# A change to a kernel

A Trainium2 kernel in Tile. Each change is traced through the code before it is run; then its result is given, and at the end why.

## The inputs

From the reference program:

~~~python
kernel_name = 'mk_adaln_ffn_d1_seqx_r4_6cd185'
~~~

The reference program's inputs, by name, type and shape:

~~~text
x: float32 [64, 64, 1024]
itok_B_0_15: int32 [64]
L0_cond_weights: float32 [16, 64, 64]
L0_ffn_qweight: int32 [1024, 768]
L0_ffn_weight_scale: float32 [1024, 1]
L0_ffn_weight_zero_point: float32 [1024, 1]
L0_ffn_bias: float32 [1024]
~~~

## The kernel

This version passes the check below.

~~~python
from contextlib import ExitStack
import concourse.bass as bass
import concourse.tile as tile
from concourse import mybir
from concourse.bass import ds, ts
from concourse._compat import with_exitstack
F32 = mybir.dt.float32
F16 = mybir.dt.float16
BF = mybir.dt.bfloat16
I32 = mybir.dt.int32
U16 = mybir.dt.uint16
AF = mybir.ActivationFunctionType
ALU = mybir.AluOpType
AX = mybir.AxisListType
QMID = 32.0
SUMS = 2.0**-13
LARGEST = 4.0
LEAST = 2.0**-100
EXPONENT = 0x7F800000
@with_exitstack
def adaln_ffn(ctx: ExitStack, tc: tile.TileContext, x, cond, cw, qw, ws, wz, bias, out):
    nc = tc.nc
    B, C, T = x.shape
    _, NK, D = cw.shape
    N = qw.shape[2]
    P = 128
    NP = B // 2
    NG = NP // 2
    KT = T // P
    LO, HI = slice(0, C), slice(C, P)
    WARM = 36
    WARM_2 = 50
    xf = x.rearrange("(i j) c t -> (j c) i t", j=2)
    of = out.rearrange("(i j) c t -> (j c) i t", j=2)
    const = ctx.enter_context(tc.tile_pool(name="const", bufs=1))
    xp = ctx.enter_context(tc.tile_pool(name="xp", bufs=6))
    ap = ctx.enter_context(tc.tile_pool(name="ap", bufs=2))
    hp = ctx.enter_context(tc.tile_pool(name="hp", bufs=2))
    sp = ctx.enter_context(tc.tile_pool(name="sp", bufs=4))
    qp = ctx.enter_context(tc.tile_pool(name="qp", bufs=3))
    ps_h = ctx.enter_context(tc.tile_pool(name="ps_h", bufs=1, space=bass.MemoryType.PSUM))
    ps_o = ctx.enter_context(tc.tile_pool(name="ps_o", bufs=2, space=bass.MemoryType.PSUM))
    ps_s = ctx.enter_context(tc.tile_pool(name="ps_s", bufs=2, space=bass.MemoryType.PSUM))
    ctx.enter_context(tc.manual_schedule())
    ctx.enter_context(nc.allow_low_precision("bounds of magnitudes alone"))
    xts = {}
    def load_pair(p):
        g, i = divmod(p, 2)
        if i == 0:
            xts[g] = xp.tile([P, 2, T], F32, name="xt")
        nc.sync.dma_start(xts[g][:, i, :], xf[:, p, :])
    def load_x(g):
        xts[g] = xp.tile([P, 2, T], F32, name="xt")
        nc.sync.dma_start(xts[g], xf[:, 2 * g : 2 * g + 2, :])
    NW = qw.shape[1] // P
    qrs = {}
    def load_q(w):
        qrs[w] = qp.tile([P, N], U16, name="qr", bufs=NW)
        nc.sync.dma_start(qrs[w], qw[0, ts(w, P), :])
    w32 = const.tile([P, NK, D], F32, name="w32")
    cb = const.tile([P, B], I32, name="cb")
    zsb = const.tile([P, N], F32, name="zsb")
    scb = const.tile([P, N], F32, name="scb")
    bib = const.tile([P, N], F32, name="bib")
    nc.scalar.dma_start(w32[LO], cw)
    nc.sync.dma_start(w32[HI], cw)
    load_pair(0)
    load_q(0)
    load_q(1)
    nc.sync.dma_start(cb, cond.partition_broadcast(P))
    load_pair(1)
    load_q(2)
    load_q(3)
    one = const.tile([P, 2], F32, name="one")
    nc.vector.memset(one, 0.0)
    nc.scalar.activation(one, one, AF.Copy, bias=1.0)
    ones = const.tile([P, P], BF, name="ones")
    nc.gpsimd.memset(ones, 0.0)
    for h in (LO, HI):
        nc.gpsimd.memset(ones[h, h], SUMS)
    spread = const.tile([NK, P], F32, name="spread")
    nc.gpsimd.memset(spread, LARGEST)
    off = const.tile([P, P], I32, name="off")
    nc.gpsimd.iota(off, pattern=[[1, P]], base=0, channel_multiplier=-1)
    eye = const.tile([P, P], F32, name="eye")
    nc.vector.tensor_scalar(eye, off, 0, None, ALU.is_equal)
    kio = const.tile([P, NK], I32, name="kio")
    nc.gpsimd.iota(kio, pattern=[[1, NK]], base=0, channel_multiplier=0)
    def powers(sums, up, down, pool):
        at_least = pool.tile([P, sums.shape[1]], F32, name="at_least")
        nc.vector.tensor_scalar(at_least, sums, LEAST, None, ALU.max)
        nc.vector.tensor_scalar(
            down.bitcast(I32), at_least.bitcast(I32), EXPONENT, EXPONENT, ALU.bitwise_and, ALU.bitwise_xor
        )
        nc.vector.tensor_scalar(up.bitcast(I32), at_least.bitcast(I32), EXPONENT, None, ALU.bitwise_and)
    qT = const.tile([P, KT, N], F16, name="qT")
    qis = {}
    def unpack(kt):
        qis[kt] = qp.tile([P, N], U16, name="qi")
        if kt in (2, 3):
            nc.vector.tensor_scalar(qis[kt], qrs[kt - 2], 6, 63, ALU.logical_shift_right, ALU.bitwise_and)
        else:
            nc.vector.tensor_scalar(qis[kt], qrs[kt if kt < 2 else kt - 2], 63, None, ALU.bitwise_and)
    def centre(kt, eng):
        if eng is nc.scalar:
            nc.scalar.activation(qT[:, kt, :], qis[kt], AF.Copy, bias=-QMID)
        else:
            eng.tensor_scalar(qT[:, kt, :], qis[kt], 1.0, -QMID, ALU.mult, ALU.add)
    tab = const.tile([P, NK, 2, D], F16, name="tab")
    wup = const.tile([P, NK], F32, name="wup")
    wdn = const.tile([P, NK], F32, name="wdn")
    wsc = const.tile([P, NK, D], F32, name="wsc")
    wmx = const.tile([P, NK], F32, name="wmx")
    tmp = {}
    def weights_largest():
        nc.vector.tensor_reduce(wmx, w32, AX.X, ALU.max, apply_absolute_value=True)
    def weights_turn():
        pt = ps_s.tile([NK, P], F32, name="pt", tag="s")
        nc.tensor.matmul(pt, lhsT=wmx, rhs=eye, start=True, stop=True)
        tmp["pt"] = pt
    def weights_diagonal():
        most = const.tile([NK, 1], F32, name="most")
        nc.vector.tensor_reduce(most, tmp["pt"], AX.X, ALU.max)
        diag = const.tile([NK, NK], F32, name="diag")
        nc.vector.tensor_scalar(diag, eye[0:NK, 0:NK], most[:, 0:1], None, ALU.mult)
        tmp["diag"] = diag
    def weights_bounds():
        pw = ps_s.tile([P, NK], F32, name="pw", tag="s")
        nc.tensor.matmul(pw, lhsT=spread, rhs=tmp["diag"], start=True, stop=True)
        tmp["pw"] = pw
    def weights_powers():
        powers(tmp["pw"], wup, wdn, const)
    def weights_scaled():
        nc.vector.tensor_tensor(wsc, w32, wdn.unsqueeze(2).to_broadcast([P, NK, D]), ALU.mult)
    def weights_high():
        nc.scalar.copy(tab[:, :, 0, :], wsc)
    def weights_low():
        nc.vector.tensor_tensor(tab[:, :, 1, :], wsc, tab[:, :, 0, :], ALU.subtract)
    cp = const.tile([P, NP], I32, name="cp")
    wupb = const.tile([P, NP], F32, name="wupb")
    hot = const.tile([P, NP, NK], F32, name="hot")
    def weights_of_pairs():
        cbv = cb.rearrange("p (i j) -> p i j", j=2)
        for j, h in enumerate((LO, HI)):
            nc.vector.tensor_copy(cp[h], cbv[h, :, j])
        nc.vector.tensor_tensor(
            hot, cp.unsqueeze(2).to_broadcast([P, NP, NK]), kio.unsqueeze(1).to_broadcast([P, NP, NK]), ALU.is_equal
        )
        nc.vector.tensor_tensor(hot, hot, wup.unsqueeze(1).to_broadcast([P, NP, NK]), ALU.mult)
        nc.vector.tensor_reduce(wupb, hot, AX.X, ALU.add)
    wsts = {}
    def select(g):
        for p in (2 * g, 2 * g + 1):
            wst = sp.tile([P, 2, 2, D], F16, name="wst")
            for j in range(2):
                k = nc.gpsimd.value_load(cb[0:1, 2 * p + j : 2 * p + j + 1], min_val=0, max_val=NK - 1)
                nc.gpsimd.tensor_copy(wst[:, :, j, :], tab[:, ds(k, 1), :, :].rearrange("p o a d -> p (o a) d"))
            wsts[p] = wst
    st = {}
    BOTH = slice(0, 2)
    def magnitudes(g, i):
        if i == 0:
            st[g] = {
                "l1": sp.tile([P, 2], BF, name="l1"),
                "xs": sp.tile([P, 2], F32, name="xs"),
                "up": sp.tile([P, 2], F32, name="up"),
                "down": sp.tile([P, 2], F32, name="down"),
                "hf": ap.tile([P, 2, T], F16, name="hf"),
                "lf": ap.tile([P, 2, T], F16, name="lf"),
                "xa": ap.tile([P, 2, 2, T], F16, name="xa"),
            }
        junk = ap.tile([P, T], BF, name="junk", bufs=1)
        nc.scalar.activation(junk, xts[g][:, i, :], AF.Abs, accum_out=st[g]["l1"][:, i : i + 1])
    def bounds(g, sl=BOTH):
        pl = ps_s.tile([P, 2], F32, name="pl", tag="s")
        nc.tensor.matmul(pl[:, sl], lhsT=ones, rhs=st[g]["l1"][:, sl], start=True, stop=True)
        st[g]["pl"] = pl
    def scales(g, sl=BOTH):
        powers(st[g]["pl"][:, sl], st[g]["up"][:, sl], st[g]["down"][:, sl], sp)
    def unscales(g):
        st[g]["u"] = sp.tile([P, 2], F32, name="u")
        nc.vector.scalar_tensor_tensor(
            st[g]["u"], st[g]["up"], 0.25, wupb[:, 2 * g : 2 * g + 2], ALU.mult, ALU.mult
        )
    ALL = slice(0, T)
    HALVES = [slice(0, T // 2), slice(T // 2, T)]
    def split_1(g, i, ts_=ALL, sums=None):
        nc.scalar.activation(
            st[g]["hf"][:, i, ts_],
            xts[g][:, i, ts_],
            AF.Copy,
            scale=st[g]["down"][:, i : i + 1],
            accum_out=st[g]["xs"][:, i : i + 1] if sums is None else sums,
        )
    def split_2(g, i, ts_=ALL):
        nc.vector.scalar_tensor_tensor(
            st[g]["lf"][:, i, ts_],
            xts[g][:, i, ts_],
            st[g]["down"][:, i : i + 1],
            st[g]["hf"][:, i, ts_],
            ALU.mult,
            ALU.subtract,
        )
    def stack_high(g, sl=BOTH, ts_=ALL):
        hf, xa = st[g]["hf"], st[g]["xa"]
        nc.sync.dma_start(xa[LO, sl, 0, ts_], hf[LO, sl, ts_])
        nc.sync.dma_start(xa[HI, sl, 1, ts_], hf[HI, sl, ts_])
    def stack_low(g, sl=BOTH, ts_=ALL):
        lf, xa = st[g]["lf"], st[g]["xa"]
        nc.sync.dma_start(xa[HI, sl, 0, ts_], lf[LO, sl, ts_])
        nc.sync.dma_start(xa[LO, sl, 1, ts_], lf[HI, sl, ts_])
    def split_sums(g):
        xs = st[g]["xs"]
        xh = sp.tile([P, 2, 2], F16, name="xh")
        for j, (h, o) in enumerate(((LO, HI), (HI, LO))):
            nc.scalar.copy(xh[h, :, j], xs[h, :])
            for i in range(2):
                s = slice(i, i + 1)
                nc.scalar.activation(xh[o, s, j], xh[h, s, j], AF.Identity, bias=xs[h, s], scale=-1.0)
        st[g]["xh"] = xh
    def feature_sums(g):
        xh = st[g]["xh"]
        pu = ps_s.tile([P, 2, 2], F32, name="pu", tag="s")
        for i in range(2):
            for a in range(2):
                nc.tensor.matmul(
                    pu[:, i, :],
                    lhsT=wsts[2 * g + i][:, a].rearrange("p j d -> p (j d)"),
                    rhs=xh[:, i, :],
                    start=(a == 0),
                    stop=(a == 1),
                )
        st[g]["pu"] = pu
    def unscale_sums(g):
        hs = sp.tile([P, 2], F32, name="hs")
        for j, h in enumerate((LO, HI)):
            nc.vector.tensor_tensor(hs[h, :], st[g]["pu"][h, :, j], st[g]["u"][h, :], ALU.mult)
        st[g]["hs"] = hs
    hs_pair = {}
    def stage1(p):
        g, i = divmod(p, 2)
        ph = ps_h.tile([P, KT, 2, D], F32, name="ph")
        for kt in range(KT):
            for j in range(2):
                for a in range(2):
                    nc.tensor.matmul(
                        ph[:, kt, j, :],
                        lhsT=st[g]["xa"][:, i, j, ts(kt, P)],
                        rhs=wsts[p][:, a, j, :],
                        start=(a == 0),
                        stop=(a == 1),
                    )
        return ph.rearrange("p k j d -> p k (j d)")
    def stage1_high(p, ph, kts=slice(0, KT)):
        if p not in hs_pair:
            hs_pair[p] = [hp.tile([P, KT, P], F16, name="hh"), hp.tile([P, KT, P], F16, name="hl")]
        nc.scalar.copy(hs_pair[p][0][:, kts, :], ph[:, kts, :])
    def stage1_low(p, ph, kts=slice(0, KT)):
        hh, hl = hs_pair[p]
        nc.vector.tensor_tensor(hl[:, kts, :], ph[:, kts, :], hh[:, kts, :], ALU.subtract)
    pos = {}
    def products(po, p, kts, ks, cols, at):
        for kt in kts:
            for k in ks:
                for c, a in zip(cols, at):
                    nc.tensor.matmul(
                        po[:, a],
                        lhsT=hs_pair[p][k][:, kt, :],
                        rhs=qT[:, kt, c],
                        start=(kt == 0 and k == 0),
                        stop=(kt == KT - 1 and k == 1),
                    )
    BANKS = [slice(0, 512), slice(512, N)]
    def stage2_tiles(p, kts, ks=range(2)):
        if p not in pos:
            pos[p] = ps_o.tile([P, N], F32, name="po", tag="po")
        products(pos[p], p, kts, ks, BANKS, BANKS)
    def stage2(p):
        pos[p] = ps_o.tile([P, N], F32, name="po", tag="po")
        for c in BANKS:
            products(pos[p], p, range(KT), range(2), [c], [c])
    def add_bias(p):
        g, i = divmod(p, 2)
        xt = xts[g][:, i, :]
        nc.gpsimd.tensor_tensor(xt, xt, bib, ALU.add)
    def zero_points(p):
        g, i = divmod(p, 2)
        zt = ap.tile([P, N], F32, name="zt")
        nc.scalar.activation(zt, zsb, AF.Copy, scale=st[g]["hs"][:, i : i + 1])
        xt = xts[g][:, i, :]
        nc.gpsimd.tensor_tensor(xt, xt, zt, ALU.add)
    def scale_out(p, cols=slice(0, N), po=None):
        g, i = divmod(p, 2)
        po = pos[p][:, cols] if po is None else po
        nc.vector.scalar_tensor_tensor(po, po, st[g]["u"][:, i : i + 1], scb[:, cols], ALU.mult, ALU.mult)
    def accumulate(p, cols=slice(0, N), po=None):
        g, i = divmod(p, 2)
        po = pos[p][:, cols] if po is None else po
        nc.vector.tensor_tensor(xts[g][:, i, cols], po, xts[g][:, i, cols], ALU.add)
    def store(p, cols=slice(0, N)):
        g, i = divmod(p, 2)
        nc.sync.dma_start(of[:, p, cols], xts[g][:, i, cols])
    pc = ps_s.tile([P, P], F32, name="pc", tag="s")
    FIRST, SECOND = slice(0, 1), slice(1, 2)
    LOWER, UPPER = slice(0, KT // 2), slice(KT // 2, KT)
    def warm(n):
        for _ in range(n):
            nc.tensor.matmul(pc, lhsT=ones, rhs=ones, start=True, stop=True)
    warm(WARM)
    weights_largest()
    weights_turn()
    magnitudes(0, 0)
    weights_diagonal()
    warm(8)
    weights_bounds()
    bounds(0, FIRST)
    scales(0, FIRST)
    weights_powers()
    weights_scaled()
    halves = sp.tile([P, 2], F32, name="halves")
    for n, c in enumerate(HALVES):
        split_1(0, 0, c, halves[:, n : n + 1])
        stack_high(0, FIRST, c)
    weights_high()
    for c in HALVES:
        split_2(0, 0, c)
        stack_low(0, FIRST, c)
    nc.scalar.activation(st[0]["xs"][:, 0:1], halves[:, 0:1], AF.Identity, bias=halves[:, 1:2])
    weights_low()
    select(0)
    for w in range(4, NW):
        load_q(w)
    load_pair(2)
    magnitudes(0, 1)
    pc = ps_s.tile([P, P], F32, name="pc", tag="s")
    warm(WARM_2)
    bounds(0, SECOND)
    scales(0, SECOND)
    split_1(0, 1)
    stack_high(0, SECOND)
    for kt in range(2):
        unpack(kt)
        centre(kt, nc.vector)
    warm(8)
    ph = stage1(0)
    unpack(2)
    centre(2, nc.vector)
    unpack(3)
    stage1_high(0, ph, LOWER)
    stage1_low(0, ph, LOWER)
    stage1_high(0, ph, UPPER)
    centre(3, nc.vector)
    stage1_low(0, ph, UPPER)
    split_2(0, 1)
    stack_low(0, SECOND)
    load_pair(3)
    nc.sync.dma_start(scb, ws.rearrange("n o -> (n o)").partition_broadcast(P))
    nc.sync.dma_start(bib, bias.partition_broadcast(P))
    nc.sync.dma_start(zsb, wz.rearrange("n o -> (n o)").partition_broadcast(P))
    load_x(2)
    unpack(4)
    centre(4, nc.scalar)
    unpack(5)
    centre(5, nc.scalar)
    unpack(6)
    centre(6, nc.vector)
    unpack(7)
    centre(7, nc.vector)
    magnitudes(1, 0)
    stage2_tiles(0, range(0, 4), [0])
    stage2_tiles(0, range(0, 4), [1])
    stage2_tiles(0, range(4, 7))
    ph = stage1(1)
    split_sums(0)
    stage1_high(1, ph, LOWER)
    stage1_high(1, ph, UPPER)
    weights_of_pairs()
    stage1_low(1, ph, LOWER)
    stage1_low(1, ph, UPPER)
    unscales(0)
    magnitudes(1, 1)
    stage2_tiles(0, range(7, KT))
    bounds(1)
    feature_sums(0)
    scales(1)
    unscales(1)
    unscale_sums(0)
    for i in range(2):
        split_1(1, i)
        split_2(1, i)
        s = slice(i, i + 1)
        stack_high(1, s)
        stack_low(1, s)
    add_bias(0)
    add_bias(1)
    select(1)
    split_sums(1)
    load_x(3)
    nc.scalar.activation(zsb, zsb, AF.Copy, bias=QMID, scale=-1.0)
    nc.gpsimd.tensor_tensor(zsb, zsb, scb, ALU.mult)
    magnitudes(2, 0)
    magnitudes(2, 1)
    def window(p):
        g, i = divmod(p, 2)
        late = p == 1
        if late:
            stage2_tiles(1, range(0, 4))
        if p + 1 < NP:
            ph = stage1(p + 1)
        if i == 1 and g + 2 < NG:
            bounds(g + 2)
        if i == 1 and g + 1 < NG:
            feature_sums(g + 1)
        scale_out(p - 1)
        if i == 1 and g + 2 < NG:
            scales(g + 2)
            unscales(g + 2)
        if i == 1 and g + 1 < NG:
            unscale_sums(g + 1)
        if p + 1 < NP:
            stage1_high(p + 1, ph)
        accumulate(p - 1)
        if p > 2:
            store(p - 1)
        if p + 1 < NP:
            stage1_low(p + 1, ph)
        if i == 0:
            if g + 3 < NG:
                load_x(g + 3)
            if g + 1 < NG:
                split_sums(g + 1)
            if g + 2 < NG:
                magnitudes(g + 2, 0)
                magnitudes(g + 2, 1)
            if g + 1 < NG:
                add_bias(p + 2)
                add_bias(p + 3)
            if g + 2 < NG:
                select(g + 2)
        else:
            if g + 2 < NG:
                for n in range(2):
                    split_1(g + 2, n)
                    split_2(g + 2, n)
                stack_high(g + 2)
                stack_low(g + 2)
            if late:
                for n in range(2):
                    add_bias(2 + n)
                zero_points(0)
                zero_points(1)
                store(0)
            if g + 1 < NG:
                zero_points(p + 1)
                zero_points(p + 2)
            if late:
                select(2)
        if late:
            stage2_tiles(1, range(4, KT))
        elif p < NP - 1:
            stage2(p)
        if p == 2:
            store(1)
    for p in range(1, NP):
        window(p)
    p = NP - 1
    for cols, pool, tag in ((slice(0, 512), ps_o, "po"), (slice(512, 768), ps_h, "ph"), (slice(768, N), ps_o, "po")):
        po = pool.tile([P, cols.stop - cols.start], F32, name="pe", tag=tag)
        products(po, p, range(KT), range(2), [cols], [slice(0, cols.stop - cols.start)])
        scale_out(p, cols, po)
        accumulate(p, cols, po)
        store(p, cols)
_FIELDS = 4
def _by_field(a):
    return a.reshape(*a.shape[:-1], -1, _FIELDS).swapaxes(-1, -2).reshape(a.shape)
def _by_feature(a):
    return a.reshape(*a.shape[:-1], _FIELDS, -1).swapaxes(-1, -2).reshape(a.shape)
def _words(a):
    halves = a.astype("<i4", copy=False).reshape(len(a), -1, 3).view("<u2").reshape(len(a), -1, 3, 2)
    return _by_field(halves.transpose(3, 2, 1, 0).reshape(2, -1, len(a)))
_LAYOUTS = {
    "x": _by_field,
    "itok_B_0_15": lambda a: a,
    "L0_cond_weights": lambda a: a.transpose(1, 0, 2),
    "L0_ffn_qweight": _words,
    "L0_ffn_weight_scale": lambda a: _by_field(a[:, 0])[:, None],
    "L0_ffn_weight_zero_point": lambda a: _by_field(a[:, 0])[:, None],
    "L0_ffn_bias": _by_field,
}
_OUTS = [((64, 64, 1024), "float32")]
def kernel(**inputs):
    import numpy as _np
    import concourse.bacc as _bacc
    import concourse.tile as _tile
    from concourse import mybir as _mybir
    from concourse.bass_utils import run_bass_kernel_spmd as _run
    nc = _bacc.Bacc("TRN2", target_bir_lowering=False, num_devices=1)
    arrays, args = {}, []
    for name, layout in _LAYOUTS.items():
        a = _np.ascontiguousarray(layout(_np.ascontiguousarray(inputs[name])))
        arrays[f"in_{name}_dram"] = a
        args.append(nc.dram_tensor(f"in_{name}_dram", a.shape, _mybir.dt.from_np(a.dtype), kind="ExternalInput").ap())
    for i, (shape, dtype) in enumerate(_OUTS):
        dt = _mybir.dt.from_np(_np.dtype(dtype))
        args.append(nc.dram_tensor(f"out_{i}_dram", shape, dt, kind="ExternalOutput").ap())
    with _tile.TileContext(nc) as tc:
        adaln_ffn(tc, *args)
    r = _run(nc, [arrays], core_ids=[0])
    got = tuple(_np.ascontiguousarray(_by_feature(_np.asarray(r.results[0][f"out_{i}_dram"]))) for i in range(len(_OUTS)))
    return got[0]
~~~

## The check

Each version is built for the chip and then run in the instruction-level simulator with its race detector on. The run must end, and the outputs must be finite and agree with the reference within bounds. A version can fail by a data race, a semaphore race, a deadlock, NaN or inf, wrong values, a read of memory that it has not written, or a refusal by the build. The simulator fills memory that was never written with NaN and refuses most reads of bytes that still belong to an earlier tile. Tile gives a tile its slot at its first write; tiles of one tag take their slots in the order in which the code first writes them, while other ready work may be reordered; a deadlock over slots is found when the kernel is built.

## Change 1, to the kernel above

~~~diff
--- before.py
+++ after.py
@@ -28,12 +28,11 @@
     NG = NP // 2
     KT = T // P
     LO, HI = slice(0, C), slice(C, P)
-    WARM = 36
-    WARM_2 = 50
+    WARM = 46
     xf = x.rearrange("(i j) c t -> (j c) i t", j=2)
     of = out.rearrange("(i j) c t -> (j c) i t", j=2)
     const = ctx.enter_context(tc.tile_pool(name="const", bufs=1))
-    xp = ctx.enter_context(tc.tile_pool(name="xp", bufs=6))
+    xp = ctx.enter_context(tc.tile_pool(name="xp", bufs=7))
     ap = ctx.enter_context(tc.tile_pool(name="ap", bufs=2))
     hp = ctx.enter_context(tc.tile_pool(name="hp", bufs=2))
     sp = ctx.enter_context(tc.tile_pool(name="sp", bufs=4))
@@ -60,39 +59,51 @@
     w32 = const.tile([P, NK, D], F32, name="w32")
     cb = const.tile([P, B], I32, name="cb")
     zsb = const.tile([P, N], F32, name="zsb")
+    zsc = const.tile([P, N], F32, name="zsc")
     scb = const.tile([P, N], F32, name="scb")
     bib = const.tile([P, N], F32, name="bib")
-    nc.scalar.dma_start(w32[LO], cw)
-    nc.sync.dma_start(w32[HI], cw)
+    nc.scalar.dma_start(cb, cond.partition_broadcast(P))
+    nc.sync.dma_start(w32[LO], cw)
+    nc.scalar.dma_start(w32[HI], cw)
     load_pair(0)
     load_q(0)
     load_q(1)
-    nc.sync.dma_start(cb, cond.partition_broadcast(P))
     load_pair(1)
-    load_q(2)
-    load_q(3)
+    for w in range(2, NW):
+        load_q(w)
+    load_pair(2)
+    load_pair(3)
+    nc.sync.dma_start(scb, ws.rearrange("n o -> (n o)").partition_broadcast(P))
+    nc.sync.dma_start(zsb, wz.rearrange("n o -> (n o)").partition_broadcast(P))
+    dummy = const.tile([P, P], BF, name="dummy")
+    nc.vector.memset(dummy, 1.0)
     one = const.tile([P, 2], F32, name="one")
     nc.vector.memset(one, 0.0)
     nc.scalar.activation(one, one, AF.Copy, bias=1.0)
+    wbd = const.tile([P, 2, P], F32, name="wbd")
+    nc.gpsimd.memset(wbd, 0.0)
     ones = const.tile([P, P], BF, name="ones")
     nc.gpsimd.memset(ones, 0.0)
     for h in (LO, HI):
         nc.gpsimd.memset(ones[h, h], SUMS)
+    all_ones = const.tile([P, P], BF, name="all_ones")
+    nc.gpsimd.memset(all_ones, SUMS)
+    half = const.tile([P, 2], F32, name="half")
+    nc.gpsimd.memset(half, 0.0)
+    for j, h in enumerate((LO, HI)):
+        nc.gpsimd.memset(half[h, j : j + 1], 1.0)
     spread = const.tile([NK, P], F32, name="spread")
     nc.gpsimd.memset(spread, LARGEST)
     off = const.tile([P, P], I32, name="off")
     nc.gpsimd.iota(off, pattern=[[1, P]], base=0, channel_multiplier=-1)
     eye = const.tile([P, P], F32, name="eye")
     nc.vector.tensor_scalar(eye, off, 0, None, ALU.is_equal)
-    kio = const.tile([P, NK], I32, name="kio")
-    nc.gpsimd.iota(kio, pattern=[[1, NK]], base=0, channel_multiplier=0)
-    def powers(sums, up, down, pool):
-        at_least = pool.tile([P, sums.shape[1]], F32, name="at_least")
-        nc.vector.tensor_scalar(at_least, sums, LEAST, None, ALU.max)
+    def powers(sums, up, down):
+        nc.vector.tensor_scalar(sums, sums, LEAST, None, ALU.max)
         nc.vector.tensor_scalar(
-            down.bitcast(I32), at_least.bitcast(I32), EXPONENT, EXPONENT, ALU.bitwise_and, ALU.bitwise_xor
+            down.bitcast(I32), sums.bitcast(I32), EXPONENT, EXPONENT, ALU.bitwise_and, ALU.bitwise_xor
         )
-        nc.vector.tensor_scalar(up.bitcast(I32), at_least.bitcast(I32), EXPONENT, None, ALU.bitwise_and)
+        nc.vector.tensor_scalar(up.bitcast(I32), sums.bitcast(I32), EXPONENT, None, ALU.bitwise_and)
     qT = const.tile([P, KT, N], F16, name="qT")
     qis = {}
     def unpack(kt):
@@ -129,39 +140,34 @@
         nc.tensor.matmul(pw, lhsT=spread, rhs=tmp["diag"], start=True, stop=True)
         tmp["pw"] = pw
     def weights_powers():
-        powers(tmp["pw"], wup, wdn, const)
+        powers(tmp["pw"], wup, wdn)
     def weights_scaled():
         nc.vector.tensor_tensor(wsc, w32, wdn.unsqueeze(2).to_broadcast([P, NK, D]), ALU.mult)
     def weights_high():
         nc.scalar.copy(tab[:, :, 0, :], wsc)
     def weights_low():
         nc.vector.tensor_tensor(tab[:, :, 1, :], wsc, tab[:, :, 0, :], ALU.subtract)
-    cp = const.tile([P, NP], I32, name="cp")
-    wupb = const.tile([P, NP], F32, name="wupb")
-    hot = const.tile([P, NP, NK], F32, name="hot")
-    def weights_of_pairs():
-        cbv = cb.rearrange("p (i j) -> p i j", j=2)
+    wsts, wugs = {}, {}
+    def select_pair(p):
+        g, i = divmod(p, 2)
+        if i == 0:
+            wsts[g] = sp.tile([P, 2, 2, 2, D], F16, name="wst")
+            wugs[g] = sp.tile([P, 2], F32, name="wug")
         for j, h in enumerate((LO, HI)):
-            nc.vector.tensor_copy(cp[h], cbv[h, :, j])
-        nc.vector.tensor_tensor(
-            hot, cp.unsqueeze(2).to_broadcast([P, NP, NK]), kio.unsqueeze(1).to_broadcast([P, NP, NK]), ALU.is_equal
-        )
-        nc.vector.tensor_tensor(hot, hot, wup.unsqueeze(1).to_broadcast([P, NP, NK]), ALU.mult)
-        nc.vector.tensor_reduce(wupb, hot, AX.X, ALU.add)
-    wsts = {}
+            k = nc.gpsimd.value_load(cb[0:1, 2 * p + j : 2 * p + j + 1], min_val=0, max_val=NK - 1)
+            nc.gpsimd.tensor_copy(wsts[g][:, i, :, j, :], tab[:, ds(k, 1), :, :].rearrange("p o a d -> p (o a) d"))
+            nc.gpsimd.tensor_copy(wugs[g][h, i : i + 1], wup[h, ds(k, 1)])
     def select(g):
         for p in (2 * g, 2 * g + 1):
-            wst = sp.tile([P, 2, 2, D], F16, name="wst")
-            for j in range(2):
-                k = nc.gpsimd.value_load(cb[0:1, 2 * p + j : 2 * p + j + 1], min_val=0, max_val=NK - 1)
-                nc.gpsimd.tensor_copy(wst[:, :, j, :], tab[:, ds(k, 1), :, :].rearrange("p o a d -> p (o a) d"))
-            wsts[p] = wst
+            select_pair(p)
     st = {}
     BOTH = slice(0, 2)
     def magnitudes(g, i):
-        if i == 0:
+        if g not in st:
             st[g] = {
                 "l1": sp.tile([P, 2], BF, name="l1"),
+                "u": sp.tile([P, 2], F32, name="u"),
+                "hs": sp.tile([P, 2], F32, name="hs"),
                 "xs": sp.tile([P, 2], F32, name="xs"),
                 "up": sp.tile([P, 2], F32, name="up"),
                 "down": sp.tile([P, 2], F32, name="down"),
@@ -176,12 +182,13 @@
         nc.tensor.matmul(pl[:, sl], lhsT=ones, rhs=st[g]["l1"][:, sl], start=True, stop=True)
         st[g]["pl"] = pl
     def scales(g, sl=BOTH):
-        powers(st[g]["pl"][:, sl], st[g]["up"][:, sl], st[g]["down"][:, sl], sp)
+        powers(st[g]["pl"][:, sl], st[g]["up"][:, sl], st[g]["down"][:, sl])
     def unscales(g):
-        st[g]["u"] = sp.tile([P, 2], F32, name="u")
-        nc.vector.scalar_tensor_tensor(
-            st[g]["u"], st[g]["up"], 0.25, wupb[:, 2 * g : 2 * g + 2], ALU.mult, ALU.mult
-        )
+        nc.vector.scalar_tensor_tensor(st[g]["u"], st[g]["up"], 0.25, wugs[g], ALU.mult, ALU.mult)
+    def scales_in_full(g):
+        pl = st[g]["pl"]
+        powers(pl, pl, st[g]["down"])
+        nc.vector.scalar_tensor_tensor(st[g]["u"], pl, 0.25, wugs[g], ALU.mult, ALU.mult)
     ALL = slice(0, T)
     HALVES = [slice(0, T // 2), slice(T // 2, T)]
     def split_1(g, i, ts_=ALL, sums=None):
@@ -225,17 +232,82 @@
             for a in range(2):
                 nc.tensor.matmul(
                     pu[:, i, :],
-                    lhsT=wsts[2 * g + i][:, a].rearrange("p j d -> p (j d)"),
+                    lhsT=wsts[g][:, i, a].rearrange("p j d -> p (j d)"),
                     rhs=xh[:, i, :],
                     start=(a == 0),
                     stop=(a == 1),
                 )
         st[g]["pu"] = pu
     def unscale_sums(g):
-        hs = sp.tile([P, 2], F32, name="hs")
         for j, h in enumerate((LO, HI)):
-            nc.vector.tensor_tensor(hs[h, :], st[g]["pu"][h, :, j], st[g]["u"][h, :], ALU.mult)
-        st[g]["hs"] = hs
+            nc.vector.tensor_tensor(st[g]["hs"][h, :], st[g]["pu"][h, :, j], st[g]["u"][h, :], ALU.mult)
+    xm = const.tile([P, 2], F32, name="xm")
+    wm = const.tile([P, 2], F32, name="wm")
+    pb = const.tile([P, 2, 2], BF, name="pb")
+    updown = const.tile([P, 2, 2, 2], F32, name="updown")
+    def early_select():
+        ks = []
+        for p in range(2):
+            for j, h in enumerate((LO, HI)):
+                k = nc.gpsimd.value_load(cb[0:1, 2 * p + j : 2 * p + j + 1], min_val=0, max_val=NK - 1)
+                nc.gpsimd.tensor_copy(wbd[h, p, h], w32[h, ds(k, 1), :].rearrange("p o d -> p (o d)"))
+                ks.append((p, h, k))
+        for p, h, k in ks:
+            nc.gpsimd.tensor_copy(wm[h, p : p + 1], wmx[h, ds(k, 1)])
+    def early_sums(p):
+        if 0 not in st:
+            st[0] = {n: const.tile([P, 2], F32, name=n + "0") for n in ("xs", "u", "hs")}
+        junk = ap.tile([P, T], BF, name="junk", bufs=1)
+        nc.scalar.activation(junk, xts[0][:, p, :], AF.Copy, accum_out=st[0]["xs"][:, p : p + 1])
+    def early_largest(p):
+        nc.vector.tensor_reduce(xm[:, p : p + 1], xts[0][:, p, :], AX.X, ALU.max, apply_absolute_value=True)
+    def early_rows(p):
+        nc.vector.tensor_scalar(pb[:, p, :], half, xm[:, p : p + 1], wm[:, p : p + 1], ALU.mult, ALU.mult)
+    def early_bounds(p):
+        pl = ps_s.tile([P, 2], F32, name="pl", tag="s")
+        nc.tensor.matmul(pl, lhsT=all_ones, rhs=pb[:, p, :], start=True, stop=True)
+        tmp["pl"] = pl
+    def early_scales(p):
+        powers(tmp["pl"], updown[:, p, 0, :], updown[:, p, 1, :])
+    def early_unscales(p):
+        for j, h in enumerate((LO, HI)):
+            nc.vector.tensor_scalar(st[0]["u"][h, p : p + 1], updown[h, p, 0, j : j + 1], 0.5, None, ALU.mult)
+    def early_stage1(p, ph):
+        for kt in range(KT):
+            nc.tensor.matmul(
+                ph[:, kt, :, :], lhsT=xts[0][:, p, ts(kt, P)], rhs=wbd[:, p, :], start=True, stop=True
+            )
+    def early_high(p, ph, kts):
+        if p not in hs_pair:
+            hs_pair[p] = [hp.tile([P, KT, P], F16, name="hh"), hp.tile([P, KT, P], F16, name="hl")]
+        for j, h in enumerate((LO, HI)):
+            nc.scalar.activation(
+                hs_pair[p][0][:, kts, h], ph[:, kts, j, :], AF.Copy, scale=updown[:, p, 1, j : j + 1]
+            )
+    def early_low(p, ph, kts):
+        hh, hl = hs_pair[p]
+        for j, h in enumerate((LO, HI)):
+            nc.vector.scalar_tensor_tensor(
+                hl[:, kts, h], ph[:, kts, j, :], updown[:, p, 1, j : j + 1], hh[:, kts, h], ALU.mult, ALU.subtract
+            )
+    def early_feature_sums(p):
+        s = slice(p, p + 1)
+        pu = ps_s.tile([P, 1], F32, name="pu", tag="s")
+        nc.tensor.matmul(pu, lhsT=wbd[:, p, :], rhs=st[0]["xs"][:, s], start=True, stop=True)
+        nc.vector.tensor_copy(st[0]["hs"][:, s], pu)
+    def early_zero_points(p):
+        zt = ap.tile([P, N], F32, name="zt")
+        nc.scalar.activation(zt, zsb, AF.Copy, scale=st[0]["hs"][:, p : p + 1])
+        tmp["zt", p] = zt
+    def early_out(p):
+        nc.vector.scalar_tensor_tensor(
+            pos[p], pos[p], st[0]["u"][:, p : p + 1], tmp["zt", p], ALU.mult, ALU.add
+        )
+        tmp["res", p] = const.tile([P, N], F32, name=f"res{p}")
+        nc.vector.tensor_tensor(tmp["res", p], pos[p], scb, ALU.mult)
+    def early_add(p):
+        xt = xts[0][:, p, :]
+        nc.gpsimd.tensor_tensor(xt, xt, tmp["res", p], ALU.add)
     hs_pair = {}
     def stage1(p):
         g, i = divmod(p, 2)
@@ -246,7 +318,7 @@
                     nc.tensor.matmul(
                         ph[:, kt, j, :],
                         lhsT=st[g]["xa"][:, i, j, ts(kt, P)],
-                        rhs=wsts[p][:, a, j, :],
+                        rhs=wsts[g][:, i, a, j, :],
                         start=(a == 0),
                         stop=(a == 1),
                     )
@@ -286,7 +358,7 @@
     def zero_points(p):
         g, i = divmod(p, 2)
         zt = ap.tile([P, N], F32, name="zt")
-        nc.scalar.activation(zt, zsb, AF.Copy, scale=st[g]["hs"][:, i : i + 1])
+        nc.scalar.activation(zt, zsc, AF.Copy, scale=st[g]["hs"][:, i : i + 1])
         xt = xts[g][:, i, :]
         nc.gpsimd.tensor_tensor(xt, xt, zt, ALU.add)
     def scale_out(p, cols=slice(0, N), po=None):
@@ -303,127 +375,137 @@
     pc = ps_s.tile([P, P], F32, name="pc", tag="s")
     FIRST, SECOND = slice(0, 1), slice(1, 2)
     LOWER, UPPER = slice(0, KT // 2), slice(KT // 2, KT)
-    def warm(n):
-        for _ in range(n):
-            nc.tensor.matmul(pc, lhsT=ones, rhs=ones, start=True, stop=True)
-    warm(WARM)
+    for _ in range(WARM):
+        nc.tensor.matmul(pc, lhsT=dummy, rhs=dummy, start=True, stop=True)
+    ph0 = ps_h.tile([P, KT, 2, D], F32, name="ph")
+    ph1 = ps_o.tile([P, KT, 2, D], F32, name="po", tag="po")
     weights_largest()
+    early_select()
+    early_sums(0)
+    early_largest(0)
+    early_rows(0)
+    early_stage1(0, ph0)
+    early_bounds(0)
+    unpack(0)
+    early_scales(0)
+    early_high(0, ph0, LOWER)
+    early_high(0, ph0, UPPER)
+    centre(0, nc.vector)
+    early_stage1(1, ph1)
     weights_turn()
-    magnitudes(0, 0)
+    unpack(1)
+    centre(1, nc.vector)
+    early_low(0, ph0, LOWER)
+    stage2_tiles(0, range(0, 2))
     weights_diagonal()
-    warm(8)
     weights_bounds()
-    bounds(0, FIRST)
-    scales(0, FIRST)
+    unpack(2)
+    centre(2, nc.scalar)
+    early_low(0, ph0, UPPER)
+    unpack(3)
+    centre(3, nc.vector)
     weights_powers()
-    weights_scaled()
-    halves = sp.tile([P, 2], F32, name="halves")
-    for n, c in enumerate(HALVES):
-        split_1(0, 0, c, halves[:, n : n + 1])
-        stack_high(0, FIRST, c)
-    weights_high()
-    for c in HALVES:
-        split_2(0, 0, c)
-        stack_low(0, FIRST, c)
-    nc.scalar.activation(st[0]["xs"][:, 0:1], halves[:, 0:1], AF.Identity, bias=halves[:, 1:2])
-    weights_low()
-    select(0)
-    for w in range(4, NW):
-        load_q(w)
-    load_pair(2)
-    magnitudes(0, 1)
-    pc = ps_s.tile([P, P], F32, name="pc", tag="s")
-    warm(WARM_2)
-    bounds(0, SECOND)
-    scales(0, SECOND)
-    split_1(0, 1)
-    stack_high(0, SECOND)
-    for kt in range(2):
-        unpack(kt)
-        centre(kt, nc.vector)
-    warm(8)
-    ph = stage1(0)
-    unpack(2)
-    centre(2, nc.vector)
-    unpack(3)
-    stage1_high(0, ph, LOWER)
-    stage1_low(0, ph, LOWER)
-    stage1_high(0, ph, UPPER)
-    centre(3, nc.vector)
-    stage1_low(0, ph, UPPER)
-    split_2(0, 1)
-    stack_low(0, SECOND)
-    load_pair(3)
-    nc.sync.dma_start(scb, ws.rearrange("n o -> (n o)").partition_broadcast(P))
-    nc.sync.dma_start(bib, bias.partition_broadcast(P))
-    nc.sync.dma_start(zsb, wz.rearrange("n o -> (n o)").partition_broadcast(P))
-    load_x(2)
+    stage2_tiles(0, range(2, 4))
+    early_largest(1)
+    early_rows(1)
+    early_bounds(1)
     unpack(4)
-    centre(4, nc.scalar)
+    centre(4, nc.vector)
+    early_scales(1)
+    magnitudes(1, 0)
     unpack(5)
     centre(5, nc.scalar)
+    early_high(1, ph1, LOWER)
+    early_high(1, ph1, UPPER)
+    stage2_tiles(0, range(4, 5))
+    bounds(1, FIRST)
+    stage2_tiles(0, range(5, 6))
     unpack(6)
     centre(6, nc.vector)
+    scales(1, FIRST)
     unpack(7)
-    centre(7, nc.vector)
-    magnitudes(1, 0)
-    stage2_tiles(0, range(0, 4), [0])
-    stage2_tiles(0, range(0, 4), [1])
-    stage2_tiles(0, range(4, 7))
-    ph = stage1(1)
-    split_sums(0)
-    stage1_high(1, ph, LOWER)
-    stage1_high(1, ph, UPPER)
-    weights_of_pairs()
-    stage1_low(1, ph, LOWER)
-    stage1_low(1, ph, UPPER)
-    unscales(0)
+    centre(7, nc.scalar)
+    split_1(1, 0)
+    stack_high(1, FIRST)
+    weights_scaled()
+    weights_high()
+    early_low(1, ph1, LOWER)
+    early_low(1, ph1, UPPER)
+    split_2(1, 0)
+    stack_low(1, FIRST)
+    load_x(2)
+    stage2_tiles(0, range(6, KT))
+    weights_low()
+    select_pair(2)
+    stage2_tiles(1, range(0, 2))
     magnitudes(1, 1)
-    stage2_tiles(0, range(7, KT))
-    bounds(1)
-    feature_sums(0)
-    scales(1)
+    bounds(1, SECOND)
+    scales(1, SECOND)
+    split_1(1, 1)
+    stack_high(1, SECOND)
+    nc.scalar.activation(zsb, zsb, AF.Copy, bias=QMID, scale=-1.0)
+    early_feature_sums(0)
+    early_zero_points(0)
+    early_unscales(0)
+    early_unscales(1)
+    split_2(1, 1)
+    stack_low(1, SECOND)
+    select_pair(3)
+    nc.sync.dma_start(bib, bias.partition_broadcast(P))
+    load_x(3)
+    stage2_tiles(1, range(2, 6))
+    ph = stage1(2)
+    stage2_tiles(1, range(6, KT))
+    early_out(0)
+    stage1_high(2, ph)
+    stage1_low(2, ph)
     unscales(1)
-    unscale_sums(0)
-    for i in range(2):
-        split_1(1, i)
-        split_2(1, i)
-        s = slice(i, i + 1)
-        stack_high(1, s)
-        stack_low(1, s)
-    add_bias(0)
-    add_bias(1)
-    select(1)
-    split_sums(1)
-    load_x(3)
-    nc.scalar.activation(zsb, zsb, AF.Copy, bias=QMID, scale=-1.0)
-    nc.gpsimd.tensor_tensor(zsb, zsb, scb, ALU.mult)
+    early_sums(1)
     magnitudes(2, 0)
     magnitudes(2, 1)
+    select(2)
+    nc.gpsimd.tensor_tensor(zsc, zsb, scb, ALU.mult)
+    split_sums(1)
     def window(p):
         g, i = divmod(p, 2)
-        late = p == 1
-        if late:
-            stage2_tiles(1, range(0, 4))
+        late = p == 2
         if p + 1 < NP:
             ph = stage1(p + 1)
+        if late:
+            bounds(2)
+            feature_sums(1)
         if i == 1 and g + 2 < NG:
             bounds(g + 2)
         if i == 1 and g + 1 < NG:
             feature_sums(g + 1)
-        scale_out(p - 1)
+        if late:
+            early_feature_sums(1)
+            early_zero_points(1)
+            early_out(1)
+            scales_in_full(2)
+            unscale_sums(1)
+        else:
+            scale_out(p - 1)
         if i == 1 and g + 2 < NG:
-            scales(g + 2)
-            unscales(g + 2)
+            scales_in_full(g + 2)
         if i == 1 and g + 1 < NG:
             unscale_sums(g + 1)
         if p + 1 < NP:
             stage1_high(p + 1, ph)
-        accumulate(p - 1)
-        if p > 2:
+        if not late:
+            accumulate(p - 1)
             store(p - 1)
         if p + 1 < NP:
             stage1_low(p + 1, ph)
+        if late:
+            for n in range(2):
+                split_1(2, n)
+                split_2(2, n)
+            stack_high(2)
+            stack_low(2)
+            for n in range(2):
+                add_bias(2 + n)
+                zero_points(2 + n)
         if i == 0:
             if g + 3 < NG:
                 load_x(g + 3)
@@ -444,24 +526,17 @@
                     split_2(g + 2, n)
                 stack_high(g + 2)
                 stack_low(g + 2)
-            if late:
-                for n in range(2):
-                    add_bias(2 + n)
-                zero_points(0)
-                zero_points(1)
-                store(0)
             if g + 1 < NG:
                 zero_points(p + 1)
                 zero_points(p + 2)
-            if late:
-                select(2)
-        if late:
-            stage2_tiles(1, range(4, KT))
-        elif p < NP - 1:
+        if p in (4, 6):
+            add_bias(p // 2 - 2)
+        if p in (5, 7):
+            early_add(p // 2 - 2)
+            store(p // 2 - 2)
+        if p < NP - 1:
             stage2(p)
-        if p == 2:
-            store(1)
-    for p in range(1, NP):
+    for p in range(2, NP):
         window(p)
     p = NP - 1
     for cols, pool, tag in ((slice(0, 512), ps_o, "po"), (slice(512, 768), ps_h, "ph"), (slice(768, N), ps_o, "po")):
~~~

### Trace

1. Hunks in order.
- `WARM` 46; `xp` bufs 6 to 7.
- New const tiles `zsc`, `dummy`, `wbd`, `all_ones`, `half`; loads reordered; `kio` removed; `powers` works in place on PSUM `sums`.
- `weights_of_pairs` removed; `select_pair` fills `wsts[g]` [P,2,2,2,D] and `wugs[g]`.
- `st[g]` gains `u`, `hs`; `scales_in_full` calls `powers(pl, pl, down)`.
- New `early_*` path for pairs 0 and 1: fp32 matmul from `xts[0]` and `wbd`, into `ph0` (tag "ph") and `ph1` (tag "po").
- `zero_points` reads `zsc`.
- Prologue reordered; `window` starts at p=2; pairs 0, 1 finish at p=4..7.

2. Sizes: B=64, C=64, T=N=1024, D=64, NP=32, NG=16, KT=8, NW=6. PSUM: "ph" 8·2·64·4 = 4096 B, 2 banks; "po" 4096 B × 2, 4 banks; "s" 2 banks. Total 8, and `ph1` is 4096 B, so the "po" slot keeps its size.

3. SBUF per partition, with NK taken as 16 from the name `itok_B_0_15`. xp 56 KiB; ap hf 8, lf 8, xa 16, junk 2, zt 8 = 42; hp 8; qp 12+6 = 18; sp about 4 plus small tiles; const: w32 4, zsb/zsc/scb/bib 16, qT 16, tab 4, wsc 4, res0/res1 8, wbd 1, small about 3 = 56. About 185 KiB. The Trainium skill, page "SBUF — State Buffer", gives about 208 KiB usable, so it fits.

4. "po" slots. First writes: `ph1` (`early_stage1(1, ph1)`) slot A, `pos[0]` slot B, `pos[1]` needs A. Its last reader `early_low(1, ph1, UPPER)` is issued before `stage2_tiles(1, range(0, 2))`. `stage2(2)` needs B, released after `early_out(0)`. `stage2(3)` needs `pos[1]`, last read in `early_out(1)` in window 2. Every release comes ahead of the write that wants it.

5. "s" slots in write order: pc, pl(early 0), pt, pw, pl(early 1), pl(1 FIRST), pl(1 SECOND), pu(early 0), then window 2: pl(2), pu(1), pu(early 1). The third in window 2 needs pl(2) or pu(1) released. Readers: `scales_in_full(2)` and `unscale_sums(1)`, both on VectorE. Traced order in the late branch: `early_feature_sums(1)` (matmul into pu, then `nc.vector.tensor_copy(st[0]["hs"][:, s], pu)`), `early_zero_points(1)`, `early_out(1)`, `scales_in_full(2)`, `unscale_sums(1)`.

6. Is that a cycle? With 2 slots, pl(2) and pu(1) hold both. The pu(early 1) matmul waits for a release, which needs `scales_in_full(2)` or `unscale_sums(1)` on VectorE. Both are written after the `tensor_copy` out of pu(early 1). The kernel runs under `tc.manual_schedule()`. If that keeps each engine in the written order, VectorE stands at the `tensor_copy`, which waits on the matmul, which waits on a release behind it in the VectorE queue. The Trainium skill, page "PSUM — Partial Sum Buffer", states that the VectorE queue is strict FIFO, so in that order the wait never ends.

7. Could reordering break the cycle? `scales_in_full(2)` needs pl(2) and `wugs[2]`, written by `select(2)` before the windows; it has no data dependence on pu(early 1). Ready work may be reordered at build time, so VectorE could take it first and free pl(2). The lines of `manual_schedule` are not printed. The passing kernel never holds three "s" tiles across such an order: odd windows write pl and pu only, both read before the next pair. The third live "s" tile is new.

8. Earlier "s" pairs close: pt takes pc's slot; pw takes pl(early 0)'s, read by `early_scales(0)` earlier; pl(early 1) follows `weights_diagonal`; pl(1 FIRST) follows `weights_powers`. Window 3's pl(3), pu(2) follow readers in window 2.

9. "zt" (2 slots): early zt0, read by `early_out(0)`; early zt1, read by `early_out(1)`; then `zero_points(2)`, `(3)`. Fine. "hh"/"hl" (2): pair 2 is written at `stage1_high(2, ph)` after the last products of pair 0. "xa"/"hf" (2): group 1 in the prologue, 2 in window 2, 3 in window 3 after `stage1(3)` ended group 1's reads. Group 0 uses no "xa" or "hf" tile.

10. "xt" with 7 slots: `xts[0]` lives until `store(1)` at p=7. Loads: 0–3 in the prologue, 4 at p=2, 5 at p=4, 6 at p=6, 7 at p=8. Seven until then, and group 1 is released by `store(3)` at p=4. "wst" (4): groups 1, 2, 3 (p=2), 4 (p=4), 5 (p=6) with group 1 last read at window 2.

11. Unwritten reads. `wm` comes from `wmx` after `weights_largest()`. `wbd` is zeroed, then its diagonal blocks filled. `bib` is loaded before any `add_bias`. `zsc` is written before window 2's `zero_points`. `xs[:, 1]` of group 0 comes from `early_sums(1)`, before `add_bias(1)` at p=6. `wugs[1]` is complete after `select_pair(3)`, before `unscales(1)`. `scales(1, FIRST)` touches column 0 of its pl only. No read precedes its writer.

12. Values. Early bound: 2^-13·Σc xm·wm, up = its power of two; |h|·down: the bit pattern gives down = 2/up, so |h·down| < 2·2·8192 = 32768, inside fp16; `u` = 0.5·up undoes it. Result: (po·u + (32−z)·hs)·scb, with `zsb` converted before `early_zero_points(0)`. Bias: `add_bias(0)` at p=4, `add_bias(1)` at p=6, adds and stores at p=5, 7. Groups 1: bias and zero points in the late block; group 2: bias at p=2, zero points at p=3. Each once. `split_sums(2)` at p=2 follows the late splits. In `scales_in_full`, `down` is taken before pl is masked in place.

13. Legality. In-place writes to PSUM are fp32 or int32, 4-byte, with one PSUM tensor input each. `early_rows` has two fp32 pointer scalars. `wup[h, ds(k, 1)]` and `w32[h, ds(k, 1), :]` with h = HI combine a partition offset with a register offset on GpSimd; the Trainium skill does not say how the builder treats this. `early_stage1` writes 128 fp32 columns per kt inside one bank with `start=True`, each a single matmul, so cleared bits harm nothing.

14. Weighing. The one fault the lines show is the third "s" tile in window 2: `early_feature_sums(1)` needs a slot held by pl(2) and pu(1), whose readers are written after its own VectorE reader. In written order this is a slot deadlock found at build; it dissolves only if VectorE runs `scales_in_full(2)` or `unscale_sums(1)` ahead, which a manual schedule makes unlikely. The register-offset copies are a lesser, unshown risk. The forecast is a deadlock.

Verdict before the run: it deadlocks (chance of passing: 33 in 100).

### Result

The version deadlocked.

~~~text
DeadlockException: Deadlock detected!
Tile pu_645 (needed by I-646, InstMatmult from kernel.py::296) is waiting for a slot of tag 's' of pool 'ps_s' (bufs=2); all of that tag's slots are held by pl_638, pu_640.
If the tiles on a line above must be live at the same time, raise bufs= for their tag or give some of them another tag.
  line 581, in kernel: with _tile.TileContext(nc) as tc:
~~~

## Trying a fix

Steps 5 and 6 found this fault: pu_645, wanted by I-646, is the tile of `early_feature_sums(1)`; pl_638 and pu_640 are those of `bounds(2)` and `feature_sums(1)`, filling bufs=2 of tag 's'. Their VectorE readers have to be written ahead of it.

~~~diff
--- before.py
+++ after.py
@@ -480,9 +480,9 @@
             feature_sums(g + 1)
         if late:
+            scales_in_full(2)
+            unscale_sums(1)
             early_feature_sums(1)
             early_zero_points(1)
             early_out(1)
-            scales_in_full(2)
-            unscale_sums(1)
         else:
             scale_out(p - 1)
~~~

Both readers need only results written before the early sums: `wugs[2]`, `u` of group 1 and the two matmuls. They free both 's' slots ahead of pu_645, and `early_out(1)` still precedes `stage2(3)`, which needs its 'po' slot. No tile or byte is added. What may remain is a fault hidden behind the build: wrong values in the early path, or the never-written `up` tiles of later groups. Neither shows in the lines, so a pass is likely. Chance of passing: 84 in 100.

The patched version passed the check.

The pass confirms that the build orders the instructions and the simulator's outputs agree; the patched version was not run on a chip. The patch cures the fault. It keeps the change whole and gives up only the place of `early_feature_sums(1)`, `early_zero_points(1)` and `early_out(1)` ahead of the two readers. "Their VectorE readers have to be written ahead of it" asks too much: pu_645 needs one slot, so writing `scales_in_full(2)` alone ahead would free one.

## Why change 1 failed

The rule: a tile takes its slot at its first write and holds it until its last use, read or write, ends, so no more than bufs tiles of a tag are live together. The message states the limit; the order comes from the code. In the original kernel each odd window wrote only `pl` and `pu`, both read within that window.

On a chip. The build stops while the instructions are being ordered, so no program exists and nothing reaches a chip.

The trace in hindsight. Steps 5 and 6 decided it. Step 10's "Seven until then" counts the loads of groups 0 to 6, but `store(3)` at p=4 and `store(5)` at p=6 release groups 1 and 2, so in written order at most five are live. Step 7 rested on the unprinted `manual_schedule`; the message settles that `scales_in_full(2)` was not moved ahead. Step 3 guessed NK=16 from a name. The patched version keeps the change's tiles and step 13's register-offset copies, so they build and pass the simulator; on a chip, not run.

To carry over. When a change adds or moves a tile of a tag with few slots, list that tag's first writes in order. Check that each tile beyond bufs finds a holder whose last use can end without waiting, through data or through the order kept on an engine, for the new tile's first write.
